# A change to a kernel

A Trainium2 kernel in Tile. Each change is traced through the code before it is run; then its result is given, and at the end why.

## The inputs

From the reference program:

~~~python
kernel_name = 'mk_gnn_resnorm_d1_gnn_r8_7450f4'
_drawn_inputs = setup_inputs
def setup_inputs(seed: int=0):
    np.random.seed(seed)
    _w = jnp.asarray
    def _rec_inputs():
        import jax
        import jax.numpy as jnp
        _gk = jax.random.key(seed)
        x = -0.0002117 + 1 * jax.random.normal(jax.random.fold_in(_gk, 1), (12500, 256), jnp.float32)
        src = jax.random.randint(jax.random.fold_in(_gk, 2), (200000,), 0, 12500, jnp.int32)
        dst = jnp.minimum((12500 * jax.random.uniform(jax.random.fold_in(_gk, 3), (200000,)) ** 2.0).astype(jnp.int32), 99999)
        _o = jnp.argsort(dst, stable=True)
        src = src[_o]
        dst = dst[_o]
        return (x, src, dst)
    x, src, dst = _rec_inputs()
    def _L0_gnn_setup():
        import jax, jax.numpy as jnp
        import numpy as np
        N_NODES = 12500
        N_EDGES = 200000
        D_FEAT = 256
        HIDDEN = 256
        OUT = 256
        def _glorot(key, shape):
            fan_in, fan_out = shape
            lim = np.sqrt(6.0 / (fan_in + fan_out))
            return jax.random.uniform(key, shape, jnp.float32, -lim, lim)
        def _sage_conv(x, src, dst, W_l, b_l, W_r):
            msgs = x[src]
            agg = jax.ops.segment_sum(msgs, dst, num_segments=N_NODES)
            deg = jax.ops.segment_sum(jnp.ones((src.shape[0],), x.dtype), dst, num_segments=N_NODES)
            mean = agg / jnp.maximum(deg, 1.0)[:, None]
            return mean @ W_l + b_l + x @ W_r
        key = jax.random.key(seed)
        ks = jax.random.split(key, 8)
        x = jax.random.normal(ks[0], (N_NODES, D_FEAT), jnp.float32)
        edge_index = jax.random.randint(ks[1], (2, N_EDGES), 0, N_NODES, jnp.int64)
        return {'x': x, 'edge_index': edge_index, 'W1_l': _glorot(ks[2], (D_FEAT, HIDDEN)), 'b1': jnp.zeros((HIDDEN,), jnp.float32), 'W1_r': _glorot(ks[3], (D_FEAT, HIDDEN)), 'W2_l': _glorot(ks[4], (HIDDEN, HIDDEN)), 'b2': jnp.zeros((HIDDEN,), jnp.float32), 'W2_r': _glorot(ks[5], (HIDDEN, HIDDEN)), 'W3': _glorot(ks[6], (HIDDEN, OUT)), 'b3': jnp.zeros((OUT,), jnp.float32)}
    _L0_gnn_all = _L0_gnn_setup()
    _L0_gnn_in = {k: v for k, v in _L0_gnn_all.items() if k in ('W1_l', 'b1', 'W1_r', 'W2_l', 'b2', 'W2_r', 'W3', 'b3')}
    del _L0_gnn_all
    return {'x': x, 'src': src, 'dst': dst, 'L0_gnn_W1_l': _L0_gnn_in['W1_l'], 'L0_gnn_b1': _L0_gnn_in['b1'], 'L0_gnn_W1_r': _L0_gnn_in['W1_r'], 'L0_gnn_W2_l': _L0_gnn_in['W2_l'], 'L0_gnn_b2': _L0_gnn_in['b2'], 'L0_gnn_W2_r': _L0_gnn_in['W2_r'], 'L0_gnn_W3': _L0_gnn_in['W3'], 'L0_gnn_b3': _L0_gnn_in['b3']}
def setup_inputs(seed=0):
    import zlib
    import numpy as np
    out = dict(_drawn_inputs(seed))
    spreads = {'L0_gnn_b1': (0.0, 0.1), 'L0_gnn_b2': (0.0, 0.1), 'L0_gnn_b3': (0.0, 0.1)}
    factors = {}
    for name, (base, spread) in spreads.items():
        noise = np.random.default_rng([zlib.crc32(name.encode()), seed]).standard_normal(out[name].shape)
        drawn = base * np.exp(spread * noise) if base else spread * noise
        out[name] = jnp.asarray(drawn.astype(out[name].dtype))
    for name, factor in factors.items():
        out[name] = (out[name] * factor).astype(out[name].dtype)
    return out
~~~

## The kernel

This version passes the check below. Parts that the changes do not touch are left out, as marked.

~~~python
from contextlib import ExitStack
import concourse.bass as bass
import concourse.tile as tile
from concourse import mybir
from concourse._compat import with_exitstack
F32 = mybir.dt.float32
F16 = mybir.dt.float16
BF16 = mybir.dt.bfloat16
I32 = mybir.dt.int32
U16 = mybir.dt.uint16
AF = mybir.ActivationFunctionType
OP = mybir.AluOpType
PSUM = bass.MemoryType.PSUM
DRAM = bass.MemoryType.DRAM
DVE = mybir.EngineType.DVE
ACT = mybir.EngineType.Activation
PE = mybir.EngineType.PE
POOL = mybir.EngineType.Pool
P = 128
LN_EPS = 1e-5
def kernel_body(tc, x, src, dst, w1l, b1, w1r, w2l, b2, w2r, w3, b3, out):
    args = (x, src, dst, w1l, b1, w1r, w2l, b2, w2r, w3, b3, out)
    flag = tc.nc.dram_tensor("unfit_d", (1, 1), I32).ap()
    by_runs(tc, *args, flag)
    with tc.tile_pool(name="flag", bufs=1) as pool:
        unfit_i = pool.tile([1, 1], I32, name="unfit_i")
        tc.nc.sync.dma_start(unfit_i, flag)
        unfit = tc.nc.values_load(
            unfit_i[0:1, 0:1], min_val=0, max_val=1,
            skip_runtime_bounds_check_because="it is clamped to 0..1 where it is made")
    with tc.If(unfit > 0):
        by_sorting(tc, *args)
# ... lines 33 to 49 left out
):
    nc = tc.nc
    N, D = x.shape
    E = src.shape[0]
    NB = -(-N // P)
    NC = D // P
    G, W = 4, 32
    NT = -(-E // P)
    NG = -(-NT // G)
    CH = -(-NT // P)
    FAR = 1 << 20
    SLACK = 8
    RB = 8
    RN = RB * P
    assert D % P == 0 and E % 2 == 0 and G * W == P
    def at_least(t):
        return N * (max(t - SLACK, 0) / NT) ** 2 - 2
    def at_most(t):
        return N * ((t + SLACK) / NT) ** 2 + 2
# ... lines 69 to 71 left out
    HT = highs[-1]
    HC = -(-HT // P)
    FIRST = P
    ROOMS = [5, 5, 7, 7] + [5] * 5 + [7] * 5 + [9] * 5
    WIDEST = max(ROOMS)
    assert HT <= 32 * len(ROOMS) and lows[1] >= FIRST
    def room(t):
        return ROOMS[t // 32]
    C0 = lows[HG1] // P
    C2 = lows[HG] // P
    PAIRS = 9 * P
# ... lines 83 to 86 left out
    consts = ctx.enter_context(tc.tile_pool(name="consts", bufs=1))
    dram = ctx.enter_context(tc.tile_pool(name="dram", bufs=1, space=DRAM))
    h_d = dram.tile([NB * P, D], F32, name="h_d")
    x3_d = dram.tile([P, NB, 3, D], BF16, name="x3_d")
    h3_d = dram.tile([P, NB, 3, D], BF16, name="h3_d")
    count_d = dram.tile([HG1 - 1, P, NB, DN], BF16, name="count_d")
    src_t = consts.tile([P, (CH - C0) * P], I32, name="src_t")
    lo_t = consts.tile([P, (CH - C0) * P], BF16, name="lo_t")
    lo_t2 = consts.tile([P, P], BF16, name="lo_t2")
    lo2 = consts.tile([P, len(groups)], F32, name="lo2")
    place = consts.tile([1, len(groups)], I32, name="place")
    low_t = consts.tile([P, HC * P], BF16, name="low_t")
    spans = [(lows[g] // P, -(-highs[g] // P)) for g in range(HG)]
    tiles_of = [highs[g] - lows[g] for g in range(HG)]
    key_t = [consts.tile([P, n], F32, name=f"key_t{g}") for g, n in enumerate(tiles_of)]
    after_t = [consts.tile([P, n], F16, name=f"after_t{g}") for g, n in enumerate(tiles_of)]
    offs = [consts.tile([1, n], I32, name=f"offs{g}") for g, n in enumerate(tiles_of)]
    ident = consts.tile([P, P], F32, name="ident")
    lane_b = consts.tile([P, P], BF16, name="lane_b")
    steps = consts.tile([P, WIDEST * NB], F16, name="steps")
    ones = consts.tile([P, 1], F32, name="ones")
    ones_b = consts.tile([P, 1], BF16, name="ones_b")
    zeros_b = consts.tile([P, P], BF16, name="zeros_b")
    TESTS = 16
    bad = consts.tile([P, TESTS], F32, name="bad")
    nc.vector.memset(bad, 0.0)
    n_tests = 0
    def test(p=P, p0=0):
        nonlocal n_tests
        n_tests += 1
        assert n_tests <= TESTS
        return bad[p0:p0 + p, n_tests - 1:n_tests]
    early = ctx.enter_context(tc.tile_pool(name="early", bufs=1))
    chosen_pool = ctx.enter_context(tc.tile_pool(name="chosen", bufs=1))
    NGOT = 4
    DW = D + 4
    got = [early.tile([P, G, DW], F32, name=f"got{i}") for i in range(NGOT)]
    sums = early.tile([P, NC, RN + P], F32, name="sums")
    degs = early.tile([1, RN + P], F32, name="degs")
    rdeg = early.tile([P, NB], F32, name="rdeg")
    with tc.tile_pool(name="setup", bufs=1) as su, \
            tc.tile_pool(name="setup_ps", bufs=2, space=PSUM) as su_ps:
        def edges(a, first, name, fill):
            t = su.tile([P, CH, P], I32, name=name)
# ... lines 131 to 146 left out
        f4_i = su.tile([G, NG], I32, name="f4_i")
        nc.vector.memset(f4_i, 0)
        f8_i = su.tile([G, n_pairs], I32, name="f8_i")
        f1_i = su.tile([1, HC * P], I32, name="f1_i")
        fours_i = su.tile([P, 1], I32, name="fours_i")
        pair_i = su.tile([P, PAIRS // P], I32, name="pair_i")
# ... lines 153 to 168 left out
        diff = su.tile([P, P], I32, name="diff")
        nc.gpsimd.iota(diff, pattern=[[1, P]], base=0, channel_multiplier=-1)
        lane = su.tile([P, P], F32, name="lane")
        nc.gpsimd.iota(lane, pattern=[[1, P]], base=0, channel_multiplier=0,
                       allow_small_or_imprecise_dtypes=True)
        fours = su.tile([1, NG], F32, name="fours")
        nc.gpsimd.iota(fours, pattern=[[1, NG]], base=0, channel_multiplier=0,
                       allow_small_or_imprecise_dtypes=True)
        part = su.tile([P, 1], I32, name="part")
        nc.gpsimd.iota(part, pattern=[[1, 1]], base=0, channel_multiplier=1)
        steps_f = su.tile([P, WIDEST * NB], F32, name="steps_f")
# ... lines 180 to 183 left out
        def columns(t, cs, to, name, t0=0, a=None, b=None):
            a, b = cs[0] * P if a is None else a, cs[1] * P if b is None else b
            for c0 in range(cs[0], cs[1], 4):
                n = min(4, cs[1] - c0)
                ps = su_ps.tile([P, 4, P], F32, name=name + "_ps", tag="col")
                for c in range(n):
                    nc.tensor.transpose(ps[:, c], t[:, c0 - t0 + c], ident)
                i, j = max(a, c0 * P), min(b, (c0 + n) * P)
                nc.vector.tensor_scalar(to[:, i - a:j - a],
                                        ps.rearrange("p c l -> p (c l)")[:, i - c0 * P:j - c0 * P],
                                        -2000.0, 32000.0, op0=OP.max, op1=OP.min)
        cold = (C0, CH)
        src_f = su.tile([P, CH, P], F32, name="src_f")
        nc.vector.tensor_copy(src_f[:, cold[0]:], src_i[:, cold[0]:])
        columns(src_f, cold, src_t, "src")
        dst_f = su.tile([P, CH, P], F32, name="dst_f")
        nc.vector.tensor_copy(dst_f, dst_i)
        first = su.tile([P, CH], F32, name="first")
        nc.vector.tensor_copy(first, dst_i[:, :, 0])
        begin = su.tile([P, CH], F32, name="begin")
        nc.vector.tensor_copy(begin[:, C0:PAIRS // P], pair_i[:, C0:])
        nc.vector.tensor_copy(begin[:, PAIRS // P:], first[:, PAIRS // P:])
        rel = su.tile([P, CH, P], F32, name="rel")
        nc.vector.tensor_tensor(rel[:, C0:], dst_f[:, C0:],
                                begin[:, C0:].unsqueeze(2).to_broadcast([P, CH - C0, P]), op=OP.subtract)
        scr = su.tile([P, CH, P], F32, name="scr")
        def others(cs, hot, to, name):
            c0, c1 = cs
            nc.vector.tensor_scalar(scr[:, c0:c1], dst_f[:, c0:c1], float(hot), float(4 * W),
                                    op0=OP.is_lt, op1=OP.mult)
            nc.vector.tensor_tensor(scr[:, c0:c1], scr[:, c0:c1], rel[:, c0:c1], op=OP.add)
            columns(scr, cs, to, name)
        others(cold, HG1 * DN, lo_t, "lo")
        others((C2, C2 + 1), HG * DN, lo_t2, "lo2")
        f4 = su.tile([G, NG], F32, name="f4")
        nc.vector.tensor_copy(f4, f4_i)
        firsts = su.tile([G, len(groups)], F32, name="firsts")
# ... lines 221 to 225 left out
        sel = su.tile([G, P], F32, name="sel")
        quarter = su.tile([G, P], I32, name="quarter")
        nc.gpsimd.iota(quarter, pattern=[[1, P]], base=0, channel_multiplier=-W)
        q_f = su.tile([G, P], F32, name="q_f")
        nc.vector.tensor_copy(q_f, quarter)
        q_ge = su.tile([G, P], F32, name="q_ge")
        nc.vector.tensor_scalar(q_ge, q_f, 0.0, None, op0=OP.is_ge)
        nc.vector.scalar_tensor_tensor(sel, q_f, float(W), q_ge, op0=OP.is_lt, op1=OP.mult)
        sel0 = su.tile([1, P], F32, name="sel0")
        nc.vector.memset(sel0, -1.0)
        after = su_ps.tile([P, len(groups)], F32, name="after", bufs=1)
        nc.tensor.matmul(after, lhsT=sel, rhs=firsts, start=True, stop=False)
        nc.tensor.matmul(after, lhsT=sel0, rhs=firsts[0:1], start=False, stop=True)
        within = su.tile([P, 1], I32, name="within")
        nc.vector.tensor_scalar(within, part, W - 1, None, op0=OP.bitwise_and)
        within_f = su.tile([P, 1], F32, name="within_f")
        nc.vector.tensor_copy(within_f, within)
        nc.vector.tensor_scalar(lo2, after, within_f, None, op0=OP.add)
# ... lines 244 to 251 left out
        bits = su.tile([P, HC, P], I32, name="bits")
        low = su.tile([P, HC, P], F32, name="low")
# ... lines 254 to 256 left out
        high = su.tile([P, HC, P], F32, name="high")
        nc.vector.tensor_scalar(bits, src_i[:, :HC], 7, None, op0=OP.arith_shift_right)
        nc.vector.tensor_copy(high, bits)
        start = su.tile([P, HC], F32, name="start")
        nc.vector.tensor_copy(start[:, 0:1], fours_i)
        nc.vector.tensor_copy(start[:, 1:], first[:, 1:HC])
        f1 = su.tile([1, HC * P], F32, name="f1")
        nc.vector.tensor_copy(f1, f1_i)
        off_f = su.tile([1, HC * P], F32, name="off_f")
        nxt_first = su.tile([P, HC], F32, name="nxt_first")
        nc.vector.tensor_copy(nxt_first, nxt_i[:, :HC, P - 1])
        most_c = max(b - a for a, b in spans)
        for g, (c0, c1) in enumerate(spans):
            n = c1 - c0
            for begins, to, name in ((start, key_t[g], "key"), (nxt_first, after_t[g], "aft")):
                at = su.tile([P, HC], F32, name="at", bufs=2)
                nc.vector.tensor_scalar(at[:, :n], begins[:, c0:c1], float(DN * g),
                                        float(DN * (g + 1)), op0=OP.max, op1=OP.min)
                key = su.tile([P, most_c, P], F32, name="key", bufs=2)
# ... lines 276 to 283 left out
        nxt_f = su.tile([P, CH, P], F32, name="nxt_f")
# ... lines 285 to 287 left out
        nc.vector.tensor_scalar(nxt_f, dst_f, float(N), None, op0=OP.is_lt)
        nc.vector.scalar_tensor_tensor(scr[:, C0:], rel[:, C0:], float(W), nxt_f[:, C0:], op0=OP.is_ge,
                                       op1=OP.mult, accum_out=test())
        scr2 = su.tile([P, len(groups)], F32, name="scr2")
        nc.vector.tensor_scalar(scr2, lo2, float(P), 0.0, op0=OP.is_ge, op1=OP.add,
                                accum_out=test())
        for sign in (-1, 1):
            law = su.tile([1, NG], F32, name="law", bufs=2)
# ... lines 296 to 299 left out
            scr4 = su.tile([1, NG], F32, name="scr4", bufs=2)
# ... lines 301 to 304 left out
        roomy = su.tile([P, HC], F32, name="roomy")
# ... lines 306 to 317 left out
        scr5 = su.tile([1, HC * P], F32, name="scr5")
        nc.vector.tensor_scalar(scr5[:, FIRST:HT], off_f[:, FIRST:HT], 1.0, 0.0, op0=OP.is_lt, op1=OP.add,
                                accum_out=test(1))
        most = su.tile([1, HC * P], F32, name="most")
# ... lines 322 to 328 left out
    def weight(w, name):
        t = consts.tile([P, NC, w.shape[1]], F32, name=name)
        nc.scalar.dma_start(t, w.rearrange("(c p) f -> p c f", p=P))
        return t
    w1l_sb, w1r_sb = weight(w1l, "w1l_sb"), weight(w1r, "w1r_sb")
    w2l_sb, w2r_sb, w3_sb = weight(w2l, "w2l_sb"), weight(w2r, "w2r_sb"), weight(w3, "w3_sb")
    biases = consts.tile([P, 3, D], F32, name="biases")
    for i, b in enumerate((b1, b2, b3)):
        nc.scalar.dma_start(biases[:, i], b[None, :].to_broadcast([P, D]))
    zero = consts.tile([P, 1], F32, name="zero")
    zeros = zero.unsqueeze(2).to_broadcast([P, NC, P])
    nc.vector.memset(zero, 0.0)
    eps = consts.tile([P, 1], F32, name="eps")
    nc.vector.memset(eps, LN_EPS)
    keep = ctx.enter_context(tc.tile_pool(name="keep", bufs=1))
    counts = [keep.tile([P, NB, DN + WIDEST + WIDEST % 2], BF16, name=f"counts{i}") for i in range(2)]
    NEAR = int(at_most(FIRST)) + room(FIRST - 1)
# ... lines 346 to 349 left out
    picks = [keep.tile([P, WIDEST * NB], BF16, name=f"pick{i}") for i in range(3)]
    work = ctx.enter_context(tc.tile_pool(name="work", bufs=2))
    part_pool = ctx.enter_context(tc.tile_pool(name="part_ps", bufs=1, space=PSUM))
    sum_pool = ctx.enter_context(tc.tile_pool(name="sum_ps", bufs=1, space=PSUM))
    block_pool = ctx.enter_context(tc.tile_pool(name="block_ps", bufs=2, space=PSUM))
    dense_pool = ctx.enter_context(tc.tile_pool(name="dense_ps", bufs=1, space=PSUM))
    count_pool = ctx.enter_context(tc.tile_pool(name="count_ps", bufs=3, space=PSUM))
    REGS = 8
    class Values:
        def __init__(self, row, i0, engine, top):
            self.row, self.i0, self.engine, self.top, self.have = row, i0, engine, top, {}
        def at(self, i):
            if i not in self.have:
                a = i - self.i0
                n = min(REGS, self.row.shape[1] - a)
                _, v = nc.values_load_multi_w_load_instructions(
                    self.row[0:1, a:a + n], engines=[self.engine], min_val=0, max_val=self.top,
                    skip_runtime_bounds_check_because="it is clamped where it is made")
                self.have = {i + k: v[k] for k in range(n)}
            return self.have[i]
    def select(g, r, second):
        t0, n = groups[g]
        lo, c0 = (lo_t2, C2) if second and t0 // P == C2 else (lo_t, C0)
        a = t0 - c0 * P + r
        one = chosen_pool.tile([P, G, W], F32, name="one", bufs=AHEAD + 1)
# ... lines 375 to 377 left out
        if r < n - 1:
            return one, None
        two = chosen_pool.tile([P, P], F32, name="two", bufs=AHEAD + 2)
        nc.vector.tensor_scalar(two, lane_b, lo2[:, g:g + 1], None, op0=OP.is_equal)
        return one, two
    def left_after(g):
        return NB if g == len(groups) - 1 else min(max(int(at_least(groups[g + 1][0]) // P), 0), NB)
    AHEAD = 2
    MOST = 3
    def layer(table, hot, block, n_pieces, dense, dense_cost):
        queue, waiting, done = [], [], set()
        def advance(i):
            b, p, left = queue[i]
            next(p)
            queue[i] = b, p, left - 1
            if left == 1:
                done.add(b)
                del queue[i]
                return True
        def begin():
            while waiting and len(queue) < MOST:
                b, *of = waiting.pop(0)
                queue.append((b, block(b, *of), n_pieces))
                advance(len(queue) - 1)
        def pieces(n):
            i = 0
            for _ in range(min(n, len(queue))):
                if not advance(i):
                    i += 1
            begin()
        filler = dense(waiting)
        spent = 0.0
        def fill(upto):
            nonlocal spent
            while spent < upto:
                spent += next(filler, 1e9)
        second = table is not x
        width = D if second else D + 1
        rounds = [(g, r) for g in range(first2 if second else 0, len(groups)) for r in range(groups[g][1])]
        begun = hot // P
        at = Values(place, 0, DVE, RN - 1)
        chosen = {i: select(*rounds[i], second) for i in range(AHEAD)}
        def gathered(i):
            (gr, r), g = rounds[i], got[i % NGOT]
            t0, n = groups[gr]
            for j in range(G):
                e = t0 + j * n + r - C0 * P
                nc.gpsimd.indirect_dma_start(
                    out=g[:, j, :D], out_offset=None, in_=table,
                    in_offset=bass.IndirectOffsetOnAxis(ap=src_t[:, e:e + 1], axis=0))
            if i + AHEAD < len(rounds):
                chosen[i + AHEAD] = select(*rounds[i + AHEAD], second)
            one, two = chosen.pop(i)
            if r == 0:
                open_ps.append(part_pool.tile([P, D + 1], F32, name="part_ps"))
            part_ps = open_ps[0]
            for j in reversed(range(G)):
                nc.tensor.matmul(part_ps[j * W:(j + 1) * W, :width], lhsT=one[:, j],
                                 rhs=g[:, j, :width], start=r == 0, stop=r == n - 1)
            if r < n - 1:
                return None
            open_ps.clear()
            some = work.tile([P, D + 1], F32, name="some")
            nc.scalar.copy(some[:, :width], part_ps[:, :width])
            return gr, some, two
        def summed(gr, some, two):
            sum_ps = sum_pool.tile([P, NC + 1, P], F32, name="sum_ps")
            for c in range(NC):
                nc.tensor.matmul(sum_ps[:, c], lhsT=some[:, c * P:(c + 1) * P], rhs=two,
                                 start=True, stop=True)
            n0 = at.at(gr)
            own = sums[:, :, bass.ds(n0, P)]
            if width > D:
                nc.tensor.matmul(sum_ps[0:1, NC], lhsT=some[:, D:D + 1], rhs=two,
                                 start=True, stop=True)
                deg = degs[:, bass.ds(n0, P)]
                nc.vector.tensor_add(deg, deg, sum_ps[0:1, NC])
            assert min(at_most(groups[gr][0]), N) + P <= P * (
                RB + min(b for b in range(hot // P, NB + 1) if b not in done))
            nc.vector.tensor_add(own, own, sum_ps[:, :NC])
        open_ps, last = [], None
        for i in range(len(rounds) + 1):
            last, before = gathered(i) if i < len(rounds) else None, last
            n = -(-sum(left for _, _, left in queue) // 4)
            pieces(-(-n // 2))
            due = dense_cost * min(1.0, (i + 1) / (len(rounds) - 8))
            fill(spent + (due - spent) * 0.5)
            if before:
                summed(*before)
                while begun < left_after(before[0]):
                    waiting.append((begun,))
                    begun += 1
                begin()
            pieces(n // 2)
            fill(due)
        fill(1e8)
        while queue or waiting:
            pieces(MOST)
    def exact(t, s):
        rest = work.tile([P, D], F32, name="rest", bufs=1)
        nc.scalar.copy(s[:, 0], t)
        nc.vector.tensor_tensor(rest, t, s[:, 0], op=OP.subtract)
        nc.scalar.copy(s[:, 1], rest)
        nc.vector.tensor_tensor(s[:, 2], rest, s[:, 1], op=OP.subtract)
    def split_rows(b):
        t = load_rows(x, N, b, "x_sb")
        s = work.tile([P, 3, D], BF16, name="parts")
        exact(t, s)
        nc.sync.dma_start(x3_d[:, b], s)
    def product(g, table3, c_sb):
        ps = dense_pool.tile([P, NC, DN], F32, name="dense_ps")
        nc.tensor.matmul(ps, lhsT=zeros_b, rhs=c_sb[:, :NC, :DN], start=True, stop=False)
        for b in range(NB):
            if b % 2 == 0:
                rows = work.tile([P, 2, 3, D], BF16, name="rows", bufs=3)
# ... lines 493 to 499 left out
        d_sb = work.tile([P, NC, DN], F32, name="d_sb", bufs=1)
        nc.scalar.copy(d_sb, ps)
        yield d_sb
    def count(g, to):
# ... lines 504 to 509 left out
        def pick(t):
# ... lines 511 to 517 left out
            if t % G == 0:
                low = work.tile([P, G, P], BF16, name="low")
# ... lines 520 to 523 left out
                if t + G >= FIRST:
                    aft = work.tile([P, G, NB], BF16, name="aft")
# ... lines 526 to 531 left out
        before = None
        for t in range(lo_g, highs[g]):
# ... lines 534 to 539 left out
            if t < FIRST:
                j = t % G
                if j == 0:
                    pss = [count_pool.tile([P, 512], F32, name="count_ps") for _ in halves]
# ... lines 544 to 554 left out
            else:
                n0 = off_act.at(t)
                for a, b in halves:
                    ps = count_pool.tile([P, 512], F32, name="count_ps")
# ... lines 559 to 568 left out
            if t == FIRST - 1:
                most = work.tile([P, 1], F32, name="most", bufs=1)
                nc.vector.tensor_reduce(most, to[:, :, :NEAR], axis=mybir.AxisListType.XY, op=OP.max)
                nc.vector.tensor_scalar(test(), most, 256.0, None, op0=OP.is_ge)
    def degrees(g, c_sb):
        n0 = g * (DN // P)
        ps = dense_pool.tile([P, NC, DN], F32, name="dense_ps")
        for j in range(DN // P):
            for b in range(NB):
                nc.tensor.matmul(ps[:, 0, j:j + 1], lhsT=c_sb[:, b, j * P:(j + 1) * P], rhs=ones_b,
                                 start=b == 0, stop=b == NB - 1)
                if b % 14 == 13:
                    yield COST_DEGREES
        deg = work.tile([P, DN // P], F32, name="d_deg", bufs=1)
        nc.vector.tensor_scalar(deg, ps[:, 0, :DN // P], 1.0, None, op0=OP.max)
        nc.vector.reciprocal(rdeg[:, n0:n0 + DN // P], deg)
    COST_DENSE, COST_DEGREES, COST_SPLIT = 0.7, 1.6, 0.8
    def count_cost(t):
        n = 1 if room(t) * NB <= 512 else 2
        return 0.45 * n if t < FIRST else 0.2 * n + 0.0011 * room(t) * NB
    def counting(g):
        return sum(count_cost(t) for t in range(lows[g], highs[g]))
    def mixed(*parts):
        costs = [c for _, c in parts]
        scale = (max(costs) + 0.3 * (sum(costs) - max(costs))) / sum(costs)
        left = [[what, c, 0.0] for what, c in parts]
        while left:
            p = min(left, key=lambda p: p[2] / p[1])
            cost = next(p[0], None)
            if cost is None:
                left.remove(p)
            else:
                p[2] += cost
                yield cost * scale
    def stored(g, c_sb):
        for b0 in range(0, NB, 14):
            nc.sync.dma_start(count_d[g, :, b0:b0 + 14], c_sb[:, b0:b0 + 14, :DN])
            yield 0.5
    def loaded(g, c_sb):
        for b0 in range(0, NB, 14):
            nc.sync.dma_start(c_sb[:, b0:b0 + 14, :DN], count_d[g, :, b0:b0 + 14])
            yield 0.5
    def dense(g, table3, c_sb, waiting, with_deg):
        for p in product(g, table3, c_sb):
            if isinstance(p, float):
                yield p
            else:
                d_sb = p
        if with_deg:
            yield from degrees(g, c_sb)
        for j in range(DN // P):
            waiting.append((g * (DN // P) + j, d_sb[:, :, j * P:(j + 1) * P]))
    def splits():
        for b in range(NB):
            split_rows(b)
            yield COST_SPLIT
    D_1 = NB * COST_DENSE + DN // P * (NB // 14) * COST_DEGREES
    D_2 = NB * COST_DENSE
    MOVED = NB // 14 * 0.5
    assert NB % 14 == 0 and HG == HG1 + 2
    def stages_1(waiting):
        for g in range(HG1 + 1):
            parts = [(count(g, counts[g % 2]), counting(g))]
            if g == 0:
                parts.append((splits(), NB * COST_SPLIT))
            else:
                parts.append((dense(g - 1, x3_d, counts[(g - 1) % 2], waiting, True), D_1))
                if g < HG1:
                    parts.append((stored(g - 1, counts[(g - 1) % 2]), MOVED))
            yield list(parts)
    def stages_2(waiting):
        order = [HG1 - 1, HG1, HG1 + 1, *range(HG1 - 1)]
        for i, g in enumerate(order):
            parts = [(dense(g, h3_d, counts[(HG1 - 1 + i) % 2], waiting, False), D_2)]
            if 1 <= i < HG - 1:
                n = order[i + 1]
                to = counts[(HG1 + i) % 2]
                parts.append((count(n, to), counting(n)) if n > HG1 else (loaded(n, to), MOVED))
            yield parts
    def staged(stages):
        def run(waiting):
            for parts in stages(waiting):
                yield from mixed(*parts)
        return run
    def cost_of(stages):
        whole = 0.0
        for parts in stages([]):
            costs = [c for _, c in parts]
            whole += max(costs) + 0.3 * (sum(costs) - max(costs))
        return whole
    def load_rows(table, n_rows, b, name):
        t = work.tile([P, D], F32, name=name, bufs=MOST if table is x else 2)
        n = min(P, n_rows - b * P)
        if n < P:
            nc.vector.memset(t, 0.0)
        nc.sync.dma_start(t[:n], table[b * P:b * P + n, :])
        return t
    def transposed(t, ps, name):
        for c in range(NC):
            nc.tensor.transpose(ps[:, c], t[:, c * P:(c + 1) * P], ident)
        s = work.tile([P, NC, P], F32, name=name)
        nc.scalar.copy(s, ps[:, :NC])
        return s
    def ring(b):
        r = (b % RB) * P
        return sums[:, :, r:r + P], degs[:, r:r + P]
    def overlap(b, with_deg):
        if b % RB == 0:
            s, d = ring(b)
            nc.vector.tensor_add(s, s, sums[:, :, RN:])
            nc.scalar.copy(sums[:, :, RN:], zeros)
            if with_deg:
                nc.vector.tensor_add(d, d, degs[:, RN:])
                nc.scalar.copy(degs[:, RN:], zeros[0:1, 0])
    def sage(own_t, b, agg, wl, wr, bias, name):
        ps = block_pool.tile([P, 2, D], F32, name="block_ps")
        for c in range(NC):
            nc.tensor.matmul(ps[:, 0], lhsT=agg[:, c], rhs=wl[:, c], start=c == 0, stop=c == NC - 1)
        for c in range(NC):
            nc.tensor.matmul(ps[:, 1], lhsT=own_t[:, c], rhs=wr[:, c], start=c == 0,
                             stop=c == NC - 1)
        own = work.tile([P, D], F32, name="own", bufs=1)
        nc.vector.tensor_add(own, ps[:, 1], bias)
        nc.vector.scalar_tensor_tensor(own, ps[:, 0], rdeg[:, b:b + 1], own, op0=OP.mult, op1=OP.add)
        h = work.tile([P, D], F32, name=name)
        nc.scalar.activation(h, own, AF.Relu)
        return h
    def turned():
        t = block_pool.tile([P, 2, D], F32, name="block_ps")
        return t.rearrange("p two (a l) -> p (two a) l", l=P)
    def first_block(b, agg=None):
        x_sb = load_rows(x, N, b, "x_sb")
        of_ring = agg is None
        yield True
        ps = turned()
        if of_ring:
            overlap(b, True)
            agg, deg_row = ring(b)
            nc.tensor.matmul(ps[:, NC, 0:1], lhsT=deg_row, rhs=ones[0:1, 0:1], start=True, stop=True)
            deg = work.tile([P, 1], F32, name="deg")
            nc.vector.tensor_scalar(deg, ps[:, NC, 0:1], 1.0, None, op0=OP.max)
            nc.vector.reciprocal(rdeg[:, b:b + 1], deg)
        x_t = transposed(x_sb, ps, "own_t")
        yield True
        h = sage(x_t, b, agg, w1l_sb, w1r_sb, biases[:, 0], "h")
        if of_ring:
            nc.scalar.copy(agg, zeros)
            nc.scalar.copy(deg_row, zeros[0:1, 0])
        nc.sync.dma_start(h_d[b * P:(b + 1) * P, :], h)
        s = work.tile([P, 3, D], BF16, name="parts")
        exact(h, s)
        nc.sync.dma_start(h3_d[:, b], s)
        yield True
    def last_block(b, agg=None):
        h_sb = load_rows(h_d, NB * P, b, "h_sb")
        x_sb = load_rows(x, N, b, "x_sb")
        of_ring = agg is None
        yield True
        if of_ring:
            overlap(b, False)
            agg, _ = ring(b)
        h_t = transposed(h_sb, turned(), "own_t")
        yield True
        h2 = sage(h_t, b, agg, w2l_sb, w2r_sb, biases[:, 1], "h")
        if of_ring:
            nc.scalar.copy(agg, zeros)
        nc.vector.tensor_add(x_sb, x_sb, biases[:, 2])
        yield True
        h2_t = transposed(h2, turned(), "own_t")
        yield True
        y = block_pool.tile([P, 2, D], F32, name="block_ps")
        for c in range(NC):
            nc.tensor.matmul(y[:, 0], lhsT=h2_t[:, c], rhs=w3_sb[:, c], start=c == 0, stop=c == NC - 1)
        z = work.tile([P, D], F32, name="z")
        nc.vector.tensor_add(z, y[:, 0], x_sb)
        stats = work.tile([P, 6], F32, name="stats")
        nc.vector.bn_stats(stats, z)
        mv = work.tile([P, 2], F32, name="mv")
        nc.vector.bn_aggr(mv, stats)
        std = work.tile([P, 1], F32, name="std")
        nc.scalar.activation(std, mv[:, 1:2], AF.Sqrt, bias=eps)
        rstd = work.tile([P, 1], F32, name="rstd")
        nc.vector.reciprocal(rstd, std)
        nc.vector.tensor_scalar(z, z, mv[:, 0:1], rstd, op0=OP.subtract, op1=OP.mult)
        n = min(P, N - b * P)
        nc.sync.dma_start(out[b * P:b * P + n, :], z[:n])
        yield True
    with tc.manual_schedule(engines={PE, POOL}):
        layer(x, HG1 * DN, first_block, 3, staged(stages_1), cost_of(stages_1))
        layer(h_d, HG * DN, last_block, 5, staged(stages_2), cost_of(stages_2))
    with tc.tile_pool(name="result", bufs=1) as su:
        bad_ps = block_pool.tile([P, 2, D], F32, name="block_ps")
        nc.tensor.matmul(bad_ps[0:1, 0, :TESTS], lhsT=ones, rhs=bad, start=True, stop=True)
        n_bad = su.tile([1, 1], F32, name="n_bad")
        nc.vector.tensor_reduce(n_bad, bad_ps[0:1, 0, :TESTS], axis=mybir.AxisListType.X, op=OP.add)
        unfit = su.tile([1, 1], I32, name="unfit")
# ... lines 765 to 782 left out
):
    nc = tc.nc
    N, D = x.shape
    E = src.shape[0]
    NB = -(-N // P)
    NC = D // P
    EP = max(p for p in range(1, P + 1) if E % p == 0)
    EC = E // EP
    NT = (E + NB * (P - 1)) // P
    NCHUNK = next(c for c in (4, 2, 1) if EC % c == 0)
    CW = EC // NCHUNK
    NONE = 128
    FAR = float((1 << 23) + P - 1)
    assert D % P == 0 and D + 1 <= 512 and NB <= P and P * NT < (1 << 23)
    consts = ctx.enter_context(tc.tile_pool(name="consts", bufs=1))
    dram = ctx.enter_context(tc.tile_pool(name="dram", bufs=1, space=DRAM))
    edges_d = dram.tile([P * NT, 1], I32, name="edges_d")
    h_d = dram.tile([NB * P, D], F32, name="h_d")
    edges_sb = consts.tile([P, NT], I32, name="edges_sb")
    rows = consts.tile([P, NT], I32, name="rows")
    lo_f = consts.tile([P, NT], F32, name="lo_f")
    block = consts.tile([1, NT], I32, name="block")
    diff = consts.tile([P, P], I32, name="diff")
    nc.gpsimd.iota(diff, pattern=[[1, P]], base=0, channel_multiplier=-1)
    lane = consts.tile([P, P], F32, name="lane")
    nc.gpsimd.iota(lane, pattern=[[1, P]], base=0, channel_multiplier=0,
                   allow_small_or_imprecise_dtypes=True)
    ident = consts.tile([P, P], F32, name="ident")
    nc.vector.tensor_scalar(ident, diff, 0.0, None, op0=OP.is_equal)
    ones = consts.tile([P, P], F32, name="ones")
    nc.vector.memset(ones, 1.0)
    def weight(w, name):
        t = consts.tile([P, NC, w.shape[1]], F32, name=name)
        nc.scalar.dma_start(t, w.rearrange("(c p) f -> p c f", p=P))
        return t
    w1l_sb, w1r_sb = weight(w1l, "w1l_sb"), weight(w1r, "w1r_sb")
    w2l_sb, w2r_sb, w3_sb = weight(w2l, "w2l_sb"), weight(w2r, "w2r_sb"), weight(w3, "w3_sb")
    b1_sb = consts.tile([1, D], F32, name="b1_sb")
    nc.scalar.dma_start(b1_sb, b1[None, :])
    b3_sb = consts.tile([1, D], F32, name="b3_sb")
    nc.scalar.dma_start(b3_sb, b3[None, :])
    b2_sb = consts.tile([P, NC], F32, name="b2_sb")
    with nc.allow_non_contiguous_dma(reason="a bias, one element per partition"):
        nc.scalar.dma_start(b2_sb, b2.rearrange("(c p) -> p c", p=P))
    eps = consts.tile([P, 1], F32, name="eps")
    nc.vector.memset(eps, LN_EPS)
    def after(later, earlier, reason):
        tc.add_manual_dep(later.ins, earlier.ins.name, mybir.DependencyInfo(
            mybir.DependencyClass.Sync, mybir.DependencyReason.DATA), reason=reason)
    with tc.tile_pool(name="sort", bufs=1) as sort, \
            tc.tile_pool(name="scan", bufs=3) as scan, \
            tc.tile_pool(name="sort_ps", bufs=1, space=PSUM) as sort_ps:
        dst_i = sort.tile([EP, EC], I32, name="dst_i")
        nc.sync.dma_start(dst_i, dst.rearrange("(p c) -> p c", p=EP))
        src_i = sort.tile([EP, EC], I32, name="src_i")
        nc.sync.dma_start(src_i, src.rearrange("(p c) -> p c", p=EP))
        nc.vector.memset(edges_sb, NONE)
        fill = nc.sync.dma_start(edges_d.rearrange("(p t) one -> p (t one)", p=P), edges_sb)
        hi_i = sort.tile([EP, EC], I32, name="hi_i")
        nc.vector.tensor_scalar(hi_i, dst_i, 7, None, op0=OP.logical_shift_right)
        hi = sort.tile([EP, EC], BF16, name="hi")
        nc.vector.tensor_copy(hi, hi_i)
        lo_i = sort.tile([EP, EC], I32, name="lo_i")
        nc.vector.tensor_scalar(lo_i, dst_i, P - 1, None, op0=OP.bitwise_and)
        packed = sort.tile([EP, EC], I32, name="packed")
        nc.vector.scalar_tensor_tensor(packed, src_i, 256.0, lo_i, op0=OP.mult, op1=OP.add)
        hist = sort.tile([EP, NB], F32, name="hist")
        for k in range(NB):
            eq = scan.tile([EP, EC], BF16, name="eq_all")
            nc.vector.tensor_scalar(eq, hi, float(k), 0.0, op0=OP.is_equal, op1=OP.add,
                                    accum_out=hist[:, k:k + 1])
        before = sort.tile([P, P], F32, name="before")
        nc.vector.tensor_scalar(before, diff, 0.0, None, op0=OP.is_gt)
        upto = sort.tile([P, P], F32, name="upto")
        nc.vector.tensor_scalar(upto, diff, 0.0, None, op0=OP.is_ge)
        def n_tiles(counts_ps, shape, name):
            f = sort.tile(shape, F32, name=name + "_f")
            nc.vector.tensor_scalar(f, counts_ps, float(P - 1), None, op0=OP.add)
            i = sort.tile(shape, I32, name=name + "_i")
            nc.vector.tensor_copy(i, f)
            s = sort.tile(shape, I32, name=name + "_s")
            nc.vector.tensor_scalar(s, i, 7, None, op0=OP.logical_shift_right)
            n = sort.tile(shape, F32, name=name)
            nc.vector.tensor_copy(n, s)
            return n
        counts = sort_ps.tile([EP, NB], F32, name="counts")
        nc.tensor.matmul(counts, lhsT=ones[:EP, :EP], rhs=hist, start=True, stop=True)
        earlier = sort_ps.tile([EP, NB], F32, name="earlier")
        nc.tensor.matmul(earlier, lhsT=before[:EP, :EP], rhs=hist, start=True, stop=True)
        tiles = n_tiles(counts, [EP, NB], "tiles")
        ends = sort.tile([EP, NB], F32, name="ends")
        nc.vector.tensor_tensor_scan(ends, ones[:EP, :NB], tiles, 0.0, op0=OP.mult, op1=OP.add)
        starts = sort.tile([EP, NB], F32, name="starts")
        nc.vector.tensor_sub(starts, ends, tiles)
        slots = sort.tile([EP, NB], F32, name="slots")
        nc.vector.tensor_scalar(slots, starts, float(P), -1.0, op0=OP.mult, op1=OP.add)
        last = sort.tile([EP, NB], F32, name="last")
        nc.vector.tensor_add(last, slots, earlier)
        counts_t = sort_ps.tile([NB, 1], F32, name="counts_t")
        nc.tensor.matmul(counts_t, lhsT=hist, rhs=ones[:EP, :1], start=True, stop=True)
        tiles_t = n_tiles(counts_t, [NB, 1], "tiles_t")
        ends_ps = sort_ps.tile([NB, 1], F32, name="ends_ps")
        nc.tensor.matmul(ends_ps, lhsT=upto[:NB, :NB], rhs=tiles_t, start=True, stop=True)
        ends_t = sort.tile([NB, 1], F32, name="ends_t")
        nc.vector.tensor_copy(ends_t, ends_ps)
        tile_no = sort.tile([NB, NT], F32, name="tile_no")
        nc.gpsimd.iota(tile_no, pattern=[[1, NT]], base=0, channel_multiplier=0,
                       allow_small_or_imprecise_dtypes=True)
        past = sort.tile([NB, NT], F32, name="past")
        nc.vector.tensor_scalar(past, tile_no, ends_t, None, op0=OP.is_ge)
        for t0 in range(0, NT, 512):
            n = min(512, NT - t0)
            block_ps = sort_ps.tile([1, 512], F32, name="block_ps")
# ... lines 896 to 899 left out
        ones_b = sort.tile([EP, CW], BF16, name="ones_b")
        nc.vector.memset(ones_b, 1.0)
        scatters = []
        for c in range(NCHUNK):
            c0 = c * CW
            slot = scan.tile([EP, CW], F32, name="slot", bufs=2)
            nc.vector.memset(slot, FAR)
            for k in range(NB):
                eq = scan.tile([EP, CW], BF16, name="eq")
                nc.vector.tensor_scalar(eq, hi[:, c0:c0 + CW], float(k), None, op0=OP.is_equal)
                run = scan.tile([EP, CW], F32, name="run")
# ... lines 911 to 915 left out
            slot_i = scan.tile([EP, CW], I32, name="slot_i", bufs=2)
            nc.vector.tensor_copy(slot_i, slot)
            slot_t = scan.tile([EP, CW], I32, name="slot_t", bufs=2)
            nc.vector.tensor_scalar(slot_t, slot_i, 7, None, op0=OP.logical_shift_right)
            slot_l = scan.tile([EP, CW], I32, name="slot_l", bufs=2)
            nc.vector.tensor_scalar(slot_l, slot_i, P - 1, None, op0=OP.bitwise_and)
            place = scan.tile([EP, CW], I32, name="place", bufs=2)
# ... lines 923 to 938 left out
        lo_all = sort.tile([P, NT], I32, name="lo_all")
        nc.vector.tensor_scalar(lo_all, edges_sb, 255, None, op0=OP.bitwise_and)
        nc.vector.tensor_copy(lo_f, lo_all)
    keep = ctx.enter_context(tc.tile_pool(name="keep", bufs=1))
    sums = keep.tile([P, NB, D + 1], F32, name="sums")
    nc.vector.memset(sums, 0.0)
    rdeg = keep.tile([P, NB], F32, name="rdeg")
    NG = 12
    got = []
    for i in range(NG):
        g = keep.tile([P, D + 1], F32, name=f"got{i}")
        nc.vector.memset(g[:, D:D + 1], 1.0)
        got.append(g)
    work = ctx.enter_context(tc.tile_pool(name="work", bufs=2))
    hot = ctx.enter_context(tc.tile_pool(name="hot", bufs=4))
    agg_ps = ctx.enter_context(tc.tile_pool(name="agg_ps", bufs=3, space=PSUM))
    tr_ps = ctx.enter_context(tc.tile_pool(name="tr_ps", bufs=2, space=PSUM))
    mm_ps = ctx.enter_context(tc.tile_pool(name="mm_ps", bufs=1, space=PSUM))
    REGS = 8
    def aggregate(table, width):
        at = []
        for t in range(NT):
# ... lines 961 to 969 left out
            one = hot.tile([P, P], F32, name="one")
            nc.vector.tensor_scalar(one, lane, lo_f[:, t:t + 1], None, op0=OP.is_equal)
            ps = agg_ps.tile([P, D + 1], F32, name="ps")
# ... lines 973 to 975 left out
    def load_rows(table, n_rows, b0, nb, name):
        t = work.tile([P, 2, D], F32, name=name)
        full = min(nb, (n_rows - b0 * P) // P)
        if full:
            nc.sync.dma_start(t[:, :full], table[b0 * P:(b0 + full) * P, :].rearrange(
                "(b p) f -> p b f", p=P))
        if full < nb:
            left = n_rows - (b0 + full) * P
            nc.vector.memset(t[:, full], 0.0)
            nc.sync.dma_start(t[:left, full], table[(b0 + full) * P:n_rows, :])
        return t
    def transposed(t, nb, name):
        ps = tr_ps.tile([P, NC, 2, P], F32, name=name + "_ps", tag="tr")
        for c in range(NC):
            for b in range(nb):
                nc.tensor.transpose(ps[:, c, b], t[:, b, c * P:(c + 1) * P], ident)
        s = work.tile([P, NC, 2, P], F32, name=name, tag=name if name == "h2_t" else "own_t")
        nc.any.tensor_copy(s[:, :, :nb], ps[:, :, :nb])
        return s
    def means(b0, nb):
        m = work.tile([P, 2, D], F32, name="mean")
        for b in range(nb):
            nc.scalar.activation(m[:, b], sums[:, b0 + b, :D], AF.Copy,
                                 scale=rdeg[:, b0 + b:b0 + b + 1])
        return transposed(m, nb, "mean_t")
    pairs = [(b0, min(2, NB - b0)) for b0 in range(0, NB, 2)]
    aggregate(x, D + 1)
    deg = work.tile([P, NB], F32, name="deg", bufs=1)
    nc.vector.tensor_scalar(deg, sums[:, :, D], 1.0, None, op0=OP.max)
    nc.vector.reciprocal(rdeg, deg)
    for b0, nb in pairs:
        x_t = transposed(load_rows(x, N, b0, nb, "x_sb"), nb, "x_t")
        mean_t = means(b0, nb)
        nc.gpsimd.memset(sums[:, b0:b0 + nb, :D], 0.0)
        h = work.tile([P, 2, D], F32, name="h")
        for b in range(nb):
            ps = mm_ps.tile([P, D], F32, name="h_ps", bufs=2)
# ... lines 1013 to 1021 left out
    for b0, nb in pairs:
        h_t = transposed(load_rows(h_d, NB * P, b0, nb, "h"), nb, "h_t")
        x_sb = load_rows(x, N, b0, nb, "x_sb")
# ... lines 1025 to 1027 left out
        ps = mm_ps.tile([P, NC, 2 * P], F32, name="h2_ps")
        h2_t = work.tile([P, NC, 2 * P], F32, name="h2_t")
# ... lines 1030 to 1035 left out
        z = work.tile([P, 2, D], F32, name="z")
        mv = work.tile([P, 2, 2], F32, name="mv")
        for b in range(nb):
            y = mm_ps.tile([P, D], F32, name="h_ps", bufs=2)
# ... lines 1040 to 1044 left out
            stats = work.tile([P, 6], F32, name="stats")
            nc.vector.bn_stats(stats, z[:, b])
            nc.vector.bn_aggr(mv[:, b], stats)
        std = work.tile([P, 2], F32, name="std")
        nc.scalar.activation(std[:, :nb], mv[:, :nb, 1], AF.Sqrt, bias=eps)
        rstd = work.tile([P, 2], F32, name="rstd")
# ... lines 1051 to 1062 left out
_INS = ["x", "src", "dst", "L0_gnn_W1_l", "L0_gnn_b1", "L0_gnn_W1_r", "L0_gnn_W2_l", "L0_gnn_b2",
        "L0_gnn_W2_r", "L0_gnn_W3", "L0_gnn_b3"]
def kernel(**inputs):
# ... lines 1066 to 1072 left out
    for name in _INS:
        a = _np.ascontiguousarray(inputs[name])
        arrays[f"in_{name}_dram"] = a
        args.append(nc.dram_tensor(f"in_{name}_dram", a.shape, _mybir.dt.from_np(a.dtype), kind="ExternalInput").ap())
    shape = inputs["x"].shape
    args.append(nc.dram_tensor("out_0_dram", shape, _mybir.dt.float32, kind="ExternalOutput").ap())
# ... lines 1079 to 1083 left out
~~~

## The check

Each version is built for the chip and then run in the instruction-level simulator with its race detector on. The run must end, and the outputs must be finite and agree with the reference within bounds. A version can fail by a data race, a semaphore race, a deadlock, NaN or inf, wrong values, a read of memory that it has not written, or a refusal by the build. The simulator fills memory that was never written with NaN and refuses most reads of bytes that still belong to an earlier tile. Tile gives a tile its slot at its first write; tiles of one tag take their slots in the order in which the code first writes them, while other ready work may be reordered; a deadlock over slots is found when the kernel is built. The race detector takes semaphore waits and drains, with what follows from them, as order. Queue order serves between TensorE's matmuls and transposes, except in the row-tile case below; on another engine it does not order a compute instruction's write after an earlier compute instruction's read, whatever the distance. It also counts as data races, when nothing orders them, two engines on one PSUM bank and 32-partition quadrant, reads included; two matmuls from different row tiles of one tiling mode into one bank and quadrant; and two Pool instructions in which different Q7 cores both read or both write the same 16 partitions, the cores being counted from each operand's start partition. A wait on an engine's compute instruction covers its earlier compute instructions. Most reads of SBUF or PSUM bytes last written under another tensor's name are refused, padding included.

## Change 1, to the kernel above

~~~diff
--- before.py
+++ after.py
@@ -383,27 +383,26 @@
     def left_after(g):
         return NB if g == len(groups) - 1 else min(max(int(at_least(groups[g + 1][0]) // P), 0), NB)
     AHEAD = 2
-    MOST = 3
+    MOST, APART = 4, 2
     def layer(table, hot, block, n_pieces, dense, dense_cost):
         queue, waiting, done = [], [], set()
-        def advance(i):
-            b, p, left = queue[i]
-            next(p)
-            queue[i] = b, p, left - 1
-            if left == 1:
-                done.add(b)
-                del queue[i]
-                return True
+        turn = 0
         def begin():
-            while waiting and len(queue) < MOST:
+            if waiting and len(queue) < MOST:
                 b, *of = waiting.pop(0)
-                queue.append((b, block(b, *of), n_pieces))
-                advance(len(queue) - 1)
-        def pieces(n):
-            i = 0
-            for _ in range(min(n, len(queue))):
-                if not advance(i):
-                    i += 1
+                p = block(b, *of)
+                next(p)
+                queue.append([b, p, n_pieces - 1, turn + APART])
+        def pieces():
+            nonlocal turn
+            turn += 1
+            left = sum(q[2] for q in queue) + len(waiting) * n_pieces
+            for q in [q for q in queue if q[3] <= turn][:-(-left // (MOST * n_pieces - n_pieces))]:
+                next(q[1])
+                q[2:] = q[2] - 1, turn + APART
+                if q[2] == 0:
+                    done.add(q[0])
+                    queue.remove(q)
             begin()
         filler = dense(waiting)
         spent = 0.0
@@ -458,8 +457,7 @@
         open_ps, last = [], None
         for i in range(len(rounds) + 1):
             last, before = gathered(i) if i < len(rounds) else None, last
-            n = -(-sum(left for _, _, left in queue) // 4)
-            pieces(-(-n // 2))
+            pieces()
             due = dense_cost * min(1.0, (i + 1) / (len(rounds) - 8))
             fill(spent + (due - spent) * 0.5)
             if before:
@@ -467,12 +465,11 @@
                 while begun < left_after(before[0]):
                     waiting.append((begun,))
                     begun += 1
-                begin()
-            pieces(n // 2)
+            pieces()
             fill(due)
         fill(1e8)
         while queue or waiting:
-            pieces(MOST)
+            pieces()
     def exact(t, s):
         rest = work.tile([P, D], F32, name="rest", bufs=1)
         nc.scalar.copy(s[:, 0], t)
@@ -657,18 +654,19 @@
             whole += max(costs) + 0.3 * (sum(costs) - max(costs))
         return whole
     def load_rows(table, n_rows, b, name):
-        t = work.tile([P, D], F32, name=name, bufs=MOST if table is x else 2)
+        t = work.tile([P, D], F32, name=name, bufs=3 if table is x else 2)
         n = min(P, n_rows - b * P)
         if n < P:
             nc.vector.memset(t, 0.0)
         nc.sync.dma_start(t[:n], table[b * P:b * P + n, :])
         return t
-    def transposed(t, ps, name):
+    def transposed(t, ps, name, more=0):
         for c in range(NC):
             nc.tensor.transpose(ps[:, c], t[:, c * P:(c + 1) * P], ident)
-        s = work.tile([P, NC, P], F32, name=name)
-        nc.scalar.copy(s, ps[:, :NC])
-        return s
+        s = work.tile([P, NC * P + 1], F32, name=name)
+        n = NC * P + more
+        nc.scalar.copy(s[:, :n], ps.rearrange("p c l -> p (c l)")[:, :n])
+        return s[:, :NC * P].rearrange("p (c l) -> p c l", l=P), s[:, NC * P:]
     def ring(b):
         r = (b % RB) * P
         return sums[:, :, r:r + P], degs[:, r:r + P]
@@ -705,10 +703,10 @@
             overlap(b, True)
             agg, deg_row = ring(b)
             nc.tensor.matmul(ps[:, NC, 0:1], lhsT=deg_row, rhs=ones[0:1, 0:1], start=True, stop=True)
-            deg = work.tile([P, 1], F32, name="deg")
-            nc.vector.tensor_scalar(deg, ps[:, NC, 0:1], 1.0, None, op0=OP.max)
+        x_t, deg = transposed(x_sb, ps, "own_t", int(of_ring))
+        if of_ring:
+            nc.vector.tensor_scalar(deg, deg, 1.0, None, op0=OP.max)
             nc.vector.reciprocal(rdeg[:, b:b + 1], deg)
-        x_t = transposed(x_sb, ps, "own_t")
         yield True
         h = sage(x_t, b, agg, w1l_sb, w1r_sb, biases[:, 0], "h")
         if of_ring:
@@ -721,20 +719,20 @@
         yield True
     def last_block(b, agg=None):
         h_sb = load_rows(h_d, NB * P, b, "h_sb")
-        x_sb = load_rows(x, N, b, "x_sb")
         of_ring = agg is None
         yield True
         if of_ring:
             overlap(b, False)
             agg, _ = ring(b)
-        h_t = transposed(h_sb, turned(), "own_t")
+        h_t, _ = transposed(h_sb, turned(), "own_t")
         yield True
         h2 = sage(h_t, b, agg, w2l_sb, w2r_sb, biases[:, 1], "h")
         if of_ring:
             nc.scalar.copy(agg, zeros)
+        x_sb = load_rows(x, N, b, "x_sb")
+        yield True
+        h2_t, _ = transposed(h2, turned(), "own_t")
         nc.vector.tensor_add(x_sb, x_sb, biases[:, 2])
-        yield True
-        h2_t = transposed(h2, turned(), "own_t")
         yield True
         y = block_pool.tile([P, 2, D], F32, name="block_ps")
         for c in range(NC):
~~~

### Trace

1. The hunks, in order.
 - `MOST, APART = 4, 2`: four blocks may be open. `advance` goes; `begin` starts one block per call; `pieces()` counts a `turn`, lets a block move again only `APART` turns later, and caps the moves per turn.
 - The round loop calls `pieces()` twice; the extra `begin()` goes; the tail loop calls `pieces()`.
 - `load_rows`: `bufs=3` for x, the same number as before. Tag `x_sb`.
 - `transposed`: `own_t` becomes `[P, NC*P+1]`; the copy from a `block_ps` bank may take one more column.
 - `first_block`: `deg` becomes that column; tag `deg` goes.
 - `last_block`: the x load moves from piece 1 to piece 3, and the bias add from piece 3 to piece 4.

2. Python state. `queue.append([b, p, n_pieces - 1, turn + APART])` is a list of four, and `q[2:] = q[2] - 1, turn + APART` replaces the last two. `first_block` yields 3 times and `last_block` 5, matching 3 and 5: one `next` in `begin`, then 2 or 4, so no StopIteration. The loop iterates over a filtered slice, so `queue.remove(q)` does not disturb it. In the tail `left` is positive, so the cap is at least 1 and each block becomes eligible in time. The tail ends.

3. The degree column. `turned()` gives `[P, 4, 128]`, so `ps[:, NC, 0:1]` is flat column 256. With `more=1`, n = 257 and the copy takes columns 0..256. Does a transpose after the degree matmul spoil column 256? The Trainium skill's PSUM page says that a start clears the written bits of the bank, not the data, and nothing accumulates into column 256 afterwards. `sage` likewise reads `ps[:, 0]` after a second start for `ps[:, 1]`. Value intact.

4. For dense blocks `more=0`: column 256 of `own_t` is not written. `if of_ring:` guards the only reads of `deg`, and the other two callers discard it with `_`. The in-place `tensor_scalar(deg, deg, ...)` is F32 in SBUF on VectorE and touches column 256 only, while the PE reads 0..255. No NaN enters there.

5. Space. `own_t` grows by 4 bytes per buffer before padding, two buffers, and tag `deg` disappears. PSUM is one bank each for part, sum and dense (DN is 256 if that tile is one bank), two for block and three for count: eight, unchanged.

6. The moved x load. Written in piece 3 under `x_sb`, biased in piece 4, read by `tensor_add(z, y[:, 0], x_sb)` in piece 5. With four blocks and three slots the fourth load waits for the oldest block's piece 5. Can an older block pass behind a younger one? Blocks begin at different turns and selection is oldest eligible first, so the older reaches every piece no later, and first within a turn. The fourth load therefore waits on something earlier in PE order than its own reader.
 The same ordering serves `h_sb` (two slots, read in piece 2) and `x_sb` in the first layer (written in piece 1, read in piece 2).

7. Tag `h`, two slots, written in piece 3 and read by PE in piece 4. Suppose A3, B3, C3, D3 all come before A4. C's `h` waits for A4; C holds `own`, D's `own` waits, and D's `block_ps` is held. C's bank has been read and is free, so A4's `turned()` gets the second bank. No cycle.

8. Tag `own_t`, two slots, filled in pieces 2 and 4 and read by PE in pieces 3 and 5. PE keeps code order under `manual_schedule`. With three outstanding, two sit in slots, the third waits in one bank and the consumer takes the other. With four outstanding before the first consumer, both banks are held and the consumer's `block_ps` cannot come: a cycle. The old limit of three blocks could not reach four; the new limit can in principle. Does the pacing produce it?

9. First layer, n=3, cap = ceil(left/9). Blocks begin at turns 0, 1, 2, 3. Z2 is at 2 and A2 at 3; at 4 Z3 goes first, then at most B2; at 5 A3 and C2. At most three are outstanding. After a cap of 1: Z2 at 0, A2 at 1, Z3 at 2 with D beginning, A3 at 3. For E to begin at 3 it must already be waiting, and left = 7 + 3 = 10 gives a cap of 2, so B2 also goes at 3 and the tie breaks. If E comes later, turn 5 has only D2, and B3 comes at 6. Three again.

10. Last layer, n=5, cap = ceil(left/15). Steady begins at s..s+3: Z2 s+2, A2 s+3, Z3 with B2 at s+4, A3 with C2 at s+5, Z4 with B3 at s+6, A4 with C3 at s+7. Producers and consumers alternate, so no more than three are outstanding. With everything uncapped, lifetime is 8 turns and the next begins fall at s+8..s+11: the same rhythm.

11. Is there an unfavourable arrival pattern? Take B and C starved in piece 1 while A5 is done at a cap of 1, then two dense blocks arriving together: left = 8 + 10 = 18, so B2 and C2 tie and D begins; next turn E begins. If another block waits, 14 + 5 = 19 gives B3 and C3, then 12 + 5 = 17 gives D2 and E2, then 10 + 5 = 15 gives B4 alone, then C4, then B5. Outstanding are D2, E2, B4, C4: the cycle. It needs a pair of arrivals on that turn and a third by two turns later.

12. Does the arrival stream do so? DN // P = 2 dense blocks join at each dense stage end; the last group may add a few together. Ring blocks otherwise arrive roughly one per two to three rounds, that is, four to six turns late in the layer. Exact turns depend on `groups` and on costs yielded by `product` and `count`, which are partly left out, so this coincidence cannot be placed. It stays a possibility, not a finding.

13. The ring assertion in `summed`. Arrival spacing above against a lifetime of 8 turns leaves about two ring blocks open; the bounds differ by 2·SLACK tiles, about two blocks, of a ring of eight. Dense blocks ahead in `waiting` raise `left` and so the cap. The assertion should hold, though the exact minimum is unseen.

14. `d_sb` has one buffer and is read in the dense blocks' piece 3. The next product ends a whole stage later, far beyond the few turns that `waiting` can delay them.

15. Weighing. Values, legality, initialisation and space close. The riskiest new access is the fourth open block's `nc.scalar.copy(s[:, :n], ...)` into `own_t`; `turn + APART` with one begin per turn spreads the blocks so that consumers come between producers. A slot deadlock at build remains the main danger, dependent on an arrival coincidence the printed lines do not show. The forecast is a pass, with a deadlock as the alternative.

Verdict before the run: it passes the check (chance of passing: 60 in 100).

### Result

The version deadlocked.

~~~text
DeadlockException: Deadlock detected!
Tile x_sb_38324 (needed by I-38325, InstMemset from kernel.py::660) is waiting for a slot of tag 'x_sb' (without tag= or offset=, a tile's tag is its name) of pool 'work' (bufs=3); all of that tag's slots are held by x_sb_38244, x_sb_38259, x_sb_38296.
Tile own_t_38277 (needed by I-38278, InstTensorCopy from kernel.py::668) is waiting for a slot of tag 'own_t' (without tag= or offset=, a tile's tag is its name) of pool 'work' (bufs=2); all of that tag's slots are held by own_t_38266, own_t_38271.
Tile block_ps_38285 (needed by I-38286, InstMatmult from kernel.py::684) is waiting for a slot of tag 'block_ps' (without tag= or offset=, a tile's tag is its name) of pool 'block_ps' (bufs=2); all of that tag's slots are held by block_ps_38274, block_ps_38279.
If the tiles on a line above must be live at the same time, raise bufs= for their tag or give some of them another tag.
  line 1077, in kernel: with _tile.TileContext(nc) as tc:
~~~

## Trying a fix

Steps 8 and 11 found this cycle: `own_t_38266` and `own_t_38271` fill the slots, two more wait in `block_ps_38274` and `block_ps_38279`, and `sage` needs `block_ps_38285`. A third `own_t` slot frees one bank; `z` in place of `x_sb` pays for it.

~~~diff
--- before.py
+++ after.py
@@ -664,5 +664,5 @@
         for c in range(NC):
             nc.tensor.transpose(ps[:, c], t[:, c * P:(c + 1) * P], ident)
-        s = work.tile([P, NC * P + 1], F32, name=name)
+        s = work.tile([P, NC * P + 1], F32, name=name, bufs=3)
         n = NC * P + more
         nc.scalar.copy(s[:, :n], ps.rearrange("p c l -> p (c l)")[:, :n])
@@ -738,6 +738,6 @@
         for c in range(NC):
             nc.tensor.matmul(y[:, 0], lhsT=h2_t[:, c], rhs=w3_sb[:, c], start=c == 0, stop=c == NC - 1)
-        z = work.tile([P, D], F32, name="z")
-        nc.vector.tensor_add(z, y[:, 0], x_sb)
+        z = x_sb
+        nc.vector.tensor_add(z, y[:, 0], z)
         stats = work.tile([P, 6], F32, name="stats")
         nc.vector.bn_stats(stats, z)
~~~

With four open blocks, three `own_t` slots leave at most one copy waiting in a bank, so the next consumer gets the other bank. The slot adds about 1 KiB per partition and dropping tag `z` frees 2 KiB, so space should hold. `x_sb` now lives until its output DMA, which waits for no later TensorE work. A second cycle that the first hid, or a fault visible only in simulation, remains the risk. Chance of passing: 83 in 100.

The patched version passed the check.

The run confirms that the build now gets past the cycle and the check passes; it was not run on a chip. The patch cures the fault for the check and keeps `MOST, APART = 4, 2`. It gives up the separate `z`, so an `x_sb` slot stays taken until the output DMA ends. Both hunks ran together, so neither that saving nor the third slot is proven alone, and no space total was shown. By the same count a limit of three open blocks would mend it too.

## Why change 1 failed

Tile frees an `own_t` slot only after the matmuls that read it, and a `block_ps` bank only after the copy out of it. PE keeps code order under `tc.manual_schedule(engines={PE, POOL})`. A consumer therefore cannot overtake producers written before it, and two slots with two banks carry three pending results, not four. The rule comes from the message and the code. The old `MOST = 3` kept a fourth result from pending. The `x_sb` wait is a consequence, behind blocks that the cycle stops.

On a chip. The build stops while the instructions are being ordered, so no program exists and nothing reaches a chip.

The trace in hindsight. Step 11 reached the cycle, "Outstanding are D2, E2, B4, C4", and step 12 set it aside as a coincidence that "cannot be placed". Step 10 had made it look remote by assuming four begins in four consecutive turns, so that "Producers and consumers alternate". Step 15 repeated this false step: one begin per turn does not ensure that "consumers come between producers".

The ids fit a milder pattern. B3 runs in turn t-1, C3 and D2 in t, B4 and E2 in t+1, C4 and D3 in t+2. Begins at t-5, t-4, t-2 and t-1 give this: one empty turn is enough for the spacing. A cap of two in t+2 needs 9 + 5w > 15, so at least two blocks were waiting, while step 11 asked for a special arrival of three. Its "It needs a pair of arrivals on that turn" is thus too strict: it holds for the schedule run there, not for the cycle. The waiting memset belongs to block 97, the only one that `n < P` selects, so the cycle arose among the last ring blocks of the layer.

Nothing printed kept that gap out: `if waiting and len(queue) < MOST` begins a block whenever one is there and fewer than four are open, whatever the spacing to the one before. Four open blocks against two `own_t` slots and two banks had no guard, which should have decided the forecast. The patched version adds the missing slot and leaves the pacing alone. Step 6 holds as an ordering argument.

To carry over. When a change raises how many interleaved blocks may be open on an engine that keeps code order, count the results that can be pending before a consumer against the slots plus the banks, less the bank that the consumer itself needs, and shift the start of one block by a turn; a regular rhythm in one hand-run schedule is no guard.
